# A change to a kernel

A Trainium2 kernel in raw Bass. Each change is traced through the code before it is run; then its result is given, and at the end why.

## The inputs

From the reference program:

~~~python
kernel_name = 'mk_xattn_seq_d2_seqx_r8_e36e69'
~~~

The reference program's inputs, by name, type and shape:

~~~text
x: float32 [64, 128, 128]
ctx_1024: float32 [64, 77, 128]
mask_Bx1xSxS2_fk0: float32 [64, 1, 128, 77]
L0_xattn_Wq: float32 [128, 128]
L0_xattn_bq: float32 [128]
L0_xattn_Wk: float32 [128, 128]
L0_xattn_bk: float32 [128]
L0_xattn_Wv: float32 [128, 128]
L0_xattn_bv: float32 [128]
L0_xattn_Wo: float32 [128, 128]
L0_xattn_bo: float32 [128]
L0_xattn_gamma: float32 [128]
L0_xattn_beta: float32 [128]
L1_xattn_attn_norm_w: float32 [128]
L1_xattn_to_qkv_w: float32 [128, 3072]
L1_xattn_to_out_w: float32 [1024, 128]
L1_xattn_persist_mem: float32 [16, 16, 64]
L1_xattn_mem_pool_norm_w: float32 [128]
L1_xattn_to_mem_tokens_w: float32 [128, 128]
L1_xattn_ff_norm_w: float32 [128]
L1_xattn_ff_w1: float32 [128, 682]
L1_xattn_ff_b1: float32 [682]
L1_xattn_ff_w2: float32 [341, 128]
L1_xattn_ff_b2: float32 [128]
~~~

## The kernel

This version passes the check below. Parts that the changes do not touch are left out, as marked.

~~~python
from contextlib import ExitStack
from functools import partial
import numpy as np
import concourse.bass as bass
from concourse import mybir
ALU = mybir.AluOpType
ACT = mybir.ActivationFunctionType
F32 = mybir.dt.float32
BF16 = mybir.dt.bfloat16
F32R = mybir.dt.float32r
AX_X = mybir.AxisListType.X
B, S, D = 64, 128, 128
S2 = 77
H = 16
HD0 = D // H
GROUP = 4
DH = 64
INNER = H * DH
PAIRS = H // 2
SEG = 64
NSEG = S // SEG
NPM, NM = 16, 16
PRE = 1 + NPM
KEYS = SEG + PRE
VW = DH + 1
DFF = 341
FCH = 3
FROWS = [128, 128, DFF - 256]
LN_EPS, RMS_EPS = 1e-5, 1.1920929e-07
CLAMP = 50.0
BANK = 512
NEG = -1e30
QK = ("q0", "k0", "q1", "k1")
def banks(ctx, nc, psum, stage, first_bank, n_banks, tasks, same_bank=()):
    names = [t[0] for t in tasks]
    steps_on = [n > 0 and name not in same_bank for n, name in enumerate(names)]
    place = [sum(steps_on[:n + 1]) % n_banks for n in range(len(names))]
    fills = [ctx.enter_context(nc.semaphore(f"{stage}_bank{first_bank + n}_filled")) for n in range(n_banks)]
    def in_bank_of(task):
        n = names.index(task)
        users = [m for m in range(len(names)) if place[m] == place[n]]
        return users, users.index(n)
    def at(task):
        return psum[:, first_bank + place[names.index(task)], :]
    def fill(task):
        return fills[place[names.index(task)]]
    def is_filled(task, seq):
        users, position = in_bank_of(task)
        return fill(task), seq * len(users) + (position + 1)
    def is_free(task, seq):
        users, position = in_bank_of(task)
        _, read, k, per_seq = tasks[users[position - 1]]
        if position > 0:
            return read, seq * per_seq + k
        return read, 0 if first(seq) else seq * per_seq + (k - per_seq)
    return at, fill, is_filled, is_free
def steps(semaphore, *names):
    return semaphore, lambda name, seq: seq * len(names) + (names.index(name) + 1)
def wait(eng, signal_count):
    signal, count = signal_count
    if not (isinstance(count, int) and count <= 0):
        eng.wait_ge(signal, count)
def passed(eng, signal):
    eng.sem_inc(signal, 1)
def first(seq):
    return isinstance(seq, int) and seq == 0
def build(nc, x, ctx_in, mask, Wq, bq, Wk, bk, Wv, bv, Wo, bo, gamma, beta, attn_norm_w, to_qkv_w,
          to_out_w, persist_mem, mem_pool_norm_w, to_mem_tokens_w, ff_norm_w, ff_w1, ff_b1, ff_w2, ff_b2,
          c_ident, c_rope, c_headmask, c_causal, c_shift, c_select, c_stack, out):
    with ExitStack() as ctx:
        def sb(name, shape, dt=F32):
            return ctx.enter_context(nc.sbuf_tensor(name, shape, dt))
        def sem(name):
            return ctx.enter_context(nc.semaphore(name))
        psum = ctx.enter_context(nc.psum_tensor("psum", [128, 8, BANK], F32))
        memv_dram = nc.dram_tensor("memv_dram", (B, INNER), F32, kind="Internal").ap()
        wq, wk, wv, wo = (sb(n, [D, D]) for n in ("wq", "wk", "wv", "wo"))
        wqkv = sb("wqkv", [D, 3 * INNER])
        wqkv_hi, wqkv_lo = (sb(n, [D, 3 * INNER], F32R) for n in ("wqkv_hi", "wqkv_lo"))
        wout = sb("wout", [128, PAIRS, D])
        wmem = sb("wmem", [D, D])
        w1 = sb("w1", [D, 2 * DFF])
        w2 = sb("w2", [128, FCH, D])
        cols = sb("cols", [128, 12])
        BQ, BK, BV, NW, PW, FW = range(6)
        ff_bias = sb("ff_bias", [128, 2, FCH])
        half_bg = sb("half_bg", [128, FCH])
        bo_rep, ga_rep, be_rep, b2_rep = (sb(n, [128, D]) for n in ("bo_rep", "ga_rep", "be_rep", "b2_rep"))
        ident = sb("ident", [128, 128])
        ident_b = sb("ident_b", [128, 128], BF16)
        rope = sb("rope", [128, 2, DH])
        headmask, head_bias = (sb(n, [128, 2, GROUP]) for n in ("headmask", "head_bias"))
        causal_b = sb("causal_b", [128, SEG], BF16)
        select_b = sb("select_b", [128, H * NSEG, KEYS], BF16)
        stack_b = sb("stack_b", [128, SEG], BF16)
        shift_b = sb("shift_b", [128, SEG], BF16)
# ... lines 97 to 109 left out
        VB = 4 * HD0 + 40
        v0 = sb("v0", [S2, 4, 4, VB])
# ... lines 112 to 125 left out
        qpad = sb("qpad", [128, PAIRS, NSEG, 2, SEG])
        kall = sb("kall", [128, PAIRS, NSEG, KEYS])
        memk = sb("memk", [128, B, PAIRS])
        vall = [sb(f"vall{s}", [KEYS, H * VW]) for s in range(NSEG)]
        mx = sb("mx", [128, PAIRS * NSEG])
        mt = sb("mt", [128, 2, 2, PAIRS * NSEG], BF16)
# ... lines 132 to 140 left out
        half_gate = sb("half_gate", [128, FCH, S])
        tanh_gate = sb("tanh_gate", [128, FCH, S])
        ug = sb("ug", [128, FCH, S])
        sT = sb("sT", [128, FCH, S])
        x1b = sb("x1b", [S, D])
        out_sb = sb("out_sb", [S, D])
        ctx_all = sb("ctx_all", [S2, B, D])
        stage = sb("stage", [128, H * NSEG * KEYS])
        stage2 = sb("stage2", [128, 3 * SEG])
        ones = sb("ones", [S2, 1])
        nhalf = sb("nhalf", [128, 1])
        pm_sb = sb("pm_sb", [NPM, INNER])
        pool_T = sb("pool_T", [D, B])
        pool_n = sb("pool_n", [B, 3, D])
        pool_st = sb("pool_st", [B, 4])
        pool_nT = sb("pool_nT", [D, B])
        memT = sb("memT", [D, B])
        memv = sb("memv", [B, INNER])
        w_in = sem("w_in")
        ctx_all_in = sem("ctx_all_in")
        pm_v_in = sem("pm_v_in")
        zeros_step = sem("zeros_step")
        zeros_set = sem("zeros_set")
        consts_cast = sem("consts_cast")
        setup_pe, setup_act, setup_dve, setup_pool = sem("setup_pe"), sem("setup_act"), sem("setup_dve"), sem("setup_pool")
        memv_stored = sem("memv_stored")
        dve_passed, pool_passed, sp_passed = sem("dve_passed"), sem("pool_passed"), sem("sp_passed")
# ... lines 168 to 187 left out
        xnT_hi_ready = sem("xnT_hi_ready")
# ... lines 189 to 225 left out
            *[(f"oT{t}", oT_ready, t + 1, 2) for t in range(2)], ("out", x1_ready, 1, 1), ("hnT", hnT_ready, 1, 1), ("gate", gate_ready, 1, 1), ("lin", sT_ready, 1, 1), ("down", out_ready, 1, 1)])
        cross_steps = steps(cross_step, "rden0", "rden1", "bn", "mean", "y")
        self_steps = steps(self_step, "hi", *[f"rden{t}" for t in range(4)])
        weight_loads = [
            (wq[:], Wq), (wk[:], Wk), (wv[:], Wv), (wo[:], Wo), (wqkv[:], to_qkv_w),
            (wout[:], to_out_w.rearrange("(c p) n -> p c n", p=128)), (wmem[:], to_mem_tokens_w), (w1[:], ff_w1),
            (w2[:, 0:2, :], ff_w2[0:256, :].rearrange("(c p) n -> p c n", p=128)), (w2[0:FROWS[2], 2, :], ff_w2[256:DFF, :]),
            (ident[:], c_ident), (rope[:], c_rope), (headmask[:].rearrange("p a b -> p (a b)"), c_headmask),
            (stage2[:, 0:SEG], c_causal), (stage2[:, SEG:2 * SEG], c_stack), (stage2[:, 2 * SEG:3 * SEG], c_shift),
            (stage[:], c_select), (pm_sb[:].rearrange("n (h d) -> n h d", h=H), persist_mem.rearrange("h n d -> n h d")),
        ]
        weight_loads += [(cols[:, n:n + 1], v.rearrange("(p a) -> p a", a=1))
                         for n, v in ((BQ, bq), (BK, bk), (BV, bv), (NW, attn_norm_w), (PW, mem_pool_norm_w), (FW, ff_norm_w))]
        for part in range(2):
            for c in range(FCH):
                lo = part * DFF + 128 * c
                weight_loads.append((ff_bias[0:FROWS[c], part, c:c + 1],
                                     ff_b1[lo:lo + FROWS[c]].rearrange("(p a) -> p a", a=1)))
        weight_loads += [(t[:], v.rearrange("(a n) -> a n", a=1).broadcast_to([128, D]))
                         for t, v in ((bo_rep, bo), (ga_rep, gamma), (be_rep, beta), (b2_rep, ff_b2))]
        WEIGHTS_IN = 16 * len(weight_loads)
        def columns(name):
            lo = INNER * (name[0] == "k") + BANK * int(name[1])
            return slice(lo, lo + BANK)
        block = ctx.enter_context(nc.Block())
        def pipeline(eng, body):
            body(0, None, None)
            body(1, 0, None)
            body(2, 1, 0)
            with eng.Fori(1, B - 2) as i:
                body(i + 2, i + 1, i)
            body(None, B - 1, B - 2)
            body(None, None, B - 1)
        @block.sync
        def _(sp):
            sp.dma_start(ctx_all[:], ctx_in.rearrange("b s d -> s b d")).then_inc(ctx_all_in, 16)
            for dst, src in weight_loads:
                sp.dma_start(dst, src).then_inc(w_in, 16)
            sp.wait_ge(zeros_set, 2)
            for s in range(NSEG):
                sp.dma_start(vall[s][SEG + 1:KEYS, 0:H * VW].rearrange("n (h w) -> n h w", h=H)[:, :, 0:DH],
                             persist_mem.rearrange("h n d -> n h d")).then_inc(pm_v_in, 16)
            sp.wait_ge(setup_act, 7)
            sp.dma_start(memv_dram, memv[:]).then_inc(memv_stored, 16)
            sp.wait_ge(memv_stored, 16)
            def store(f):
                sp.wait_ge(out_ready, f + 1)
                passed(sp, sp_passed)
                sp.dma_start(out[bass.ds(f, 1), :, :].rearrange("b s d -> (b s) d"), out_sb[:]).then_inc(out_stored, 16)
            def body(c, a, f):
                if c is not None:
                    if not first(c):
                        wait(sp, cross_filled("inT", c - 1))
                        passed(sp, sp_passed)
                    wait(sp, (xb_ready, c))
                    passed(sp, sp_passed)
                    sp.dma_start(x_sb[:], x[bass.ds(c, 1), :, :].rearrange("b s d -> (b s) d")).then_inc(inputs_in, 16)
                    sp.dma_start(ctx_sb[:], ctx_in[bass.ds(c, 1), :, :].rearrange("b s d -> (b s) d")).then_inc(inputs_in, 16)
                    sp.dma_start(mask_sb[:], mask[bass.ds(c, 1), :, :, :].rearrange("b u s k -> (b u s) k")).then_inc(inputs_in, 16)
                if a is not None:
                    if not first(a):
                        wait(sp, self_filled("pv3", a - 1))
                        passed(sp, sp_passed)
                    for s in range(NSEG):
                        sp.dma_start(vall[s][SEG:SEG + 1, 0:H * VW].rearrange("n (h w) -> n h w", h=H)[:, :, 0:DH],
                                     memv_dram[bass.ds(a, 1), :].rearrange("b (h d) -> b h d", h=H)).then_inc(memv_in, 16)
                if f is not None and not first(f):
                    store(f - 1)
            pipeline(sp, body)
            store(B - 1)
            sp.wait_ge(out_stored, 16 * B)
        @block.gpsimd
        def _(pool):
            for t in (*vall, qpad, v0, mt, half_gate, tanh_gate):
                nc.gpsimd.memset(t[:], 0.0).then_inc(zeros_step, 1)
            pool.wait_ge(zeros_step, 7)
            nc.gpsimd.memset(ones[:], 1.0)
            nc.gpsimd.memset(nhalf[:], -0.5)
            nc.gpsimd.memset(v0[:, :, :, 4 * HD0:5 * HD0], 1.0)
            for s in range(NSEG):
                nc.gpsimd.memset(vall[s][:, 0:H * VW].rearrange("n (h w) -> n h w", h=H)[:, :, DH:VW], 1.0).then_inc(zeros_step, 1)
            pool.wait_ge(zeros_step, 9)
            for s in range(NSEG):
                mem_col = vall[s][SEG:SEG + 1, 0:H * VW].rearrange("n (h w) -> n h w", h=H)[:, :, DH:VW]
                nc.gpsimd.memset(mem_col, float(NM)).then_inc(zeros_set, 1)
            pool.wait_ge(w_in, WEIGHTS_IN)
            pool.wait_ge(setup_dve, 3)
            nc.gpsimd.tensor_tensor(pool_st[:, 2:3], pool_st[:, 1:2], nhalf[0:B, :], ALU.pow).then_inc(setup_pool, 1)
            pool.wait_ge(setup_act, 7)
            def body(c, a, f):
                def rotated(name):
                    pool.wait_ge(rope_ready, a * 4 + (QK.index(name) + 1))
                    sl = columns(name)
                    nc.gpsimd.tensor_tensor(ra[:, sl], ra[:, sl], rb[:, sl], ALU.add).then_inc(rot_ready, 1)
                def lower(which):
                    rest, lo, width = ((q0T_rest, qmask_lo, S), (k0T_rest, kmask_lo, S2))[which]
                    return nc.gpsimd.tensor_tensor(lo[:], headmask[:, which, :].unsqueeze(2).broadcast_to([D, GROUP, width]),
                                                   rest[:].unsqueeze(1).broadcast_to([D, GROUP, width]), ALU.mult)
                if c is not None:
                    pool.wait_ge(qk0_ready, c + 1)
                    nc.gpsimd.tensor_tensor(q0T_rest[:], q0T[:], q0T_hi[:].bitcast(F32), ALU.subtract)
                    nc.gpsimd.tensor_tensor(k0T_rest[:], k0T[:], k0T_hi[:].bitcast(F32), ALU.subtract).then_inc(rest0_step, 1)
                    pool.wait_ge(rest0_step, c + 1)
                    lower(1)
                if f is not None:
                    pool.wait_ge(ms1_ready, f + 1)
                    nc.gpsimd.tensor_tensor(st1[:, 2:3], st1[:, 0:1], nhalf[:], ALU.pow).then_inc(rms1_ready, 1)
                if c is not None:
                    lower(0).then_inc(lo0_ready, 1)
                if a is not None:
                    for name in QK:
                        rotated(name)
                if a is not None:
                    if not first(a):
                        wait(pool, self_filled("score3", a - 1))
                    mk = memk[:, bass.ds(a, 1), :].rearrange("p b c -> p c b").unsqueeze(2).broadcast_to([128, PAIRS, NSEG, 1])
                    nc.gpsimd.tensor_copy(kall[:, :, :, SEG:SEG + 1], mk).then_inc(memk_ready, 1)
                if f is not None:
                    pool.wait_ge(gate_ready, f + 1)
                    wait(pool, (sT_ready, f))
                    nc.gpsimd.tensor_tensor(ug[:], tanh_gate[:], half_gate[:], ALU.mult).then_inc(tanh_step, 1)
                    pool.wait_ge(tanh_step, f + 1)
                    nc.gpsimd.tensor_tensor(ug[:], ug[:], half_gate[:], ALU.add).then_inc(silu_ready, 1)
                if c is not None:
                    pool.wait_ge(inputs_in, c * 48 + 48)
                    wait(pool, (xn_ready, c))
                    nc.gpsimd.tensor_tensor(xb[:], x_sb[:], bo_rep[:], ALU.add).then_inc(xb_ready, 1)
                if a is not None:
                    pool.wait_ge(xn_ready, a + 1)
                    wait(pool, (x1_ready, a))
                    passed(pool, pool_passed)
                    nc.gpsimd.tensor_scalar(y_keep[:], y[:], 1.0, 0.0, ALU.mult, ALU.add).then_inc(ykeep_ready, 1)
                if f is not None:
                    pool.wait_ge(x1_ready, f + 1)
                    wait(pool, (out_ready, f))
                    nc.gpsimd.tensor_tensor(x1b[:], x1[:], b2_rep[:], ALU.add).then_inc(x1b_ready, 1)
                if c is not None:
                    pool.wait_ge(var0_ready, c + 1)
                    nc.gpsimd.tensor_tensor(st0[:, 3:4], st0[:, 2:3], nhalf[:], ALU.pow).then_inc(rstd0_ready, 1)
                    pool.wait_ge(ms0_ready, c + 1)
                    nc.gpsimd.tensor_tensor(st0[:, 6:7], st0[:, 4:5], nhalf[:], ALU.pow).then_inc(rms0_ready, 1)
            pipeline(pool, body)
        @block.scalar
        def _(act):
            copy = lambda out, in_, **k: nc.scalar.activation(out, in_, ACT.Copy, **k)
            bank = lambda n: psum[:, n, :]
            act.wait_ge(w_in, WEIGHTS_IN)
            for n in range(FCH):
                nc.scalar.mul(half_bg[0:FROWS[n], n:n + 1], ff_bias[0:FROWS[n], 1, n:n + 1], 0.5)
            act.wait_ge(setup_pe, 1)
            copy(pool_T[:], bank(0)[:, 0:B], scale=1.0 / S2).then_inc(setup_act, 1)
            act.wait_ge(setup_pe, 3)
            copy(pool_nT[:], bank(2)[:, 0:B], scale=cols[:, PW:PW + 1]).then_inc(setup_act, 1)
            act.wait_ge(setup_pe, 4)
            copy(memT[:], bank(3)[:, 0:B]).then_inc(setup_act, 1)
            act.wait_ge(setup_pe, 5)
            copy(memk[:].rearrange("p b c -> p c b"), bank(4).rearrange("p (c b) -> p c b", c=PAIRS)).then_inc(setup_act, 1)
            for t in range(2):
                copy(memv[:, BANK * t:BANK * (t + 1)], bank(5 + t)[0:B, :], scale=float(NM)).then_inc(setup_act, 1)
            pk = bank(7)[:, 0:PAIRS * NPM].rearrange("p (c n) -> p c n", c=PAIRS)
            for s in range(NSEG):
                last = copy(kall[:, :, s, SEG + 1:KEYS], pk)
            last.then_inc(setup_act, 1)
            act.wait_ge(zeros_set, 2)
            def body(c, a, f):
                def values(t):
                    wait(act, self_filled(f"v{t}", a))
                    for s in range(NSEG):
                        dst = vall[s][0:SEG, VW * 8 * t:VW * 8 * (t + 1)].rearrange("n (h w) -> n h w", h=8)[:, :, 0:DH]
                        last = copy(dst, self_at(f"v{t}")[SEG * s:SEG * (s + 1), :].rearrange("n (h d) -> n h d", h=8))
                    last.then_inc(v_ready, 1)
                def turned(t):
                    wait(act, self_filled(f"q{t}T", a))
                    for h in range(2):
                        rows = slice(DH * h, DH * (h + 1))
                        last = copy(qpad[rows, 4 * t:4 * t + 4, :, h, :],
                                    self_at(f"q{t}T")[rows, :].rearrange("p (c s i) -> p c s i", c=4, s=NSEG))
                    last.then_inc(q_ready, 1)
                def heads(t):
                    wait(act, ff_filled(f"oT{t}", f))
                    copy(oT[:, 4 * t:4 * t + 4, :].rearrange("p c s -> p (c s)"), ff_at(f"oT{t}")).then_inc(oT_ready, 1)
                def exp_cross(t):
                    act.wait_ge(clip_ready, c * 4 + (t + 1))
                    zt = z0[:, 4 * t:4 * t + 4, :]
                    nc.scalar.activation(zt, zt, ACT.Exp, scale=float(HD0) ** -0.5).then_inc(exp0_ready, 1)
                if c is not None:
                    wait(act, cross_filled("inT", c))
                    wait(act, (z_ready, c * 4))
                    p = cross_at("inT")
                    copy(xT[:], p[:, 0:S])
# ... lines 416 to 435 left out
                if f is not None:
                    wait(act, ff_filled("hnT", f))
                    copy(hnT[:], ff_at("hnT")[:, 0:S], scale=cols[:, FW:FW + 1]).then_inc(hnT_ready, 1)
                if a is not None:
                    values(0)
                if f is not None:
                    wait(act, ff_filled("gate", f))
                    for n in range(FCH):
                        m = FROWS[n]
# ... lines 445 to 454 left out
                if a is not None:
                    turned(1)
                    values(1)
                    for t in range(4):
                        wait(act, self_filled(f"score{t}", a))
                        nc.scalar.activation(probs[:, 2 * t:2 * t + 2, :, :, :].rearrange("k c s h i -> k (c s h i)"),
                                             self_at(f"score{t}")[0:KEYS, :], ACT.Exp, scale=float(DH) ** -0.5).then_inc(probs_ready, 1)
                if c is not None:
                    wait(act, self_filled("xnT", c))
                    copy(xnT_hi[:], self_at("xnT")[:, 0:S], scale=cols[:, NW:NW + 1]).then_inc(xnT_hi_ready, 1)
            pipeline(act, body)
        @block.vector
        def _(dve):
            V = nc.vector
            def then(ins, steps_of, name, seq):
                semaphore, done = steps_of
                ins.then_inc(semaphore, 1)
                wait(dve, (semaphore, done(name, seq)))
            dve.wait_ge(w_in, WEIGHTS_IN)
            for which, bias in ((0, BQ), (1, BK)):
                V.tensor_scalar(head_bias[:, which, :], headmask[:, which, :], cols[:, bias:bias + 1], None, ALU.mult)
            V.tensor_copy(ident_b[:], ident[:])
            V.tensor_copy(causal_b[:], stage2[:, 0:SEG])
            V.tensor_copy(stack_b[:], stage2[:, SEG:2 * SEG])
            V.tensor_copy(shift_b[:], stage2[:, 2 * SEG:3 * SEG])
            V.tensor_copy(select_b[:].rearrange("p n k -> p (n k)"), stage[:])
            V.tensor_copy(wqkv_hi[:], wqkv[:]).then_inc(consts_cast, 1)
            dve.wait_ge(consts_cast, 1)
            V.tensor_tensor(wqkv_lo[:], wqkv[:], wqkv_hi[:].bitcast(F32), ALU.subtract).then_inc(consts_cast, 1)
            dve.wait_ge(setup_pe, 2)
            V.tensor_tensor(bo_rep[:], psum[:, 1, 256:256 + D], bo_rep[:], ALU.add)
            V.tensor_copy(pool_n[:, 0, :], psum[0:B, 1, 0:D]).then_inc(setup_dve, 1)
            dve.wait_ge(setup_dve, 1)
            V.tensor_tensor_reduce(out=pool_n[:, 1, :], in0=pool_n[:, 0, :], in1=pool_n[:, 0, :], scale=1.0, scalar=0.0,
                                   op0=ALU.mult, op1=ALU.add, accum_out=pool_st[:, 0:1]).then_inc(setup_dve, 1)
            dve.wait_ge(setup_dve, 2)
            V.tensor_scalar(pool_st[:, 1:2], pool_st[:, 0:1], 1.0 / D, RMS_EPS, ALU.mult, ALU.add).then_inc(setup_dve, 1)
            dve.wait_ge(setup_pool, 1)
            V.tensor_scalar(pool_n[:, 2, :], pool_n[:, 0, :], pool_st[:, 2:3], None, ALU.mult).then_inc(setup_dve, 1)
            dve.wait_ge(zeros_set, 2)
            def body(c, a, f):
                def rotary(name):
                    wait(dve, self_filled(name, a))
                    sl = columns(name)
                    p = self_at(name).rearrange("n (h d) -> n h d", h=8)
                    V.tensor_tensor(ra[:, sl].rearrange("n (h d) -> n h d", h=8), p,
                                    rope[:, 0, :].unsqueeze(1).broadcast_to([S, 8, DH]), ALU.mult)
                    p = self_at(name).rearrange("n (h e t) -> n h e t", h=8, t=2)[:, :, :, ::-1]
                    V.tensor_tensor(rb[:, sl].rearrange("n (h e t) -> n h e t", h=8, t=2), p,
                                    rope[:, 1, :].rearrange("n (e t) -> n e t", t=2).unsqueeze(1).broadcast_to([S, 8, DH // 2, 2]),
                                    ALU.mult).then_inc(rope_ready, 1)
                def masked(t):
                    wait(dve, cross_filled(f"score{t}", c))
                    V.tensor_tensor(z0[:, 4 * t:4 * t + 4, :], cross_at(f"score{t}")[0:S2, :].rearrange("k (h q) -> k h q", h=4),
                                    wT[:].unsqueeze(1).broadcast_to([S2, 4, S]), ALU.mult).then_inc(z_ready, 1)
                def clamped(t):
                    lim = CLAMP * float(HD0) ** 0.5
                    zt = z0[:, 4 * t:4 * t + 4, :]
                    dve.wait_ge(z_ready, c * 4 + (t + 1))
                    passed(dve, dve_passed)
                    V.tensor_scalar(zt, zt, lim, -lim, ALU.min, ALU.max).then_inc(clip_ready, 1)
                def context_sums(t):
                    wait(dve, cross_filled(f"pv{t}", c))
                    V.reciprocal(rden0[:, t, :], cross_at(f"pv{t}")[:, 0:S]).then_inc(cross_step, 1)
# ... lines 519 to 525 left out
                def normalised(t):
                    wait(dve, self_filled(f"pv{t}", a))
                    p = self_at(f"pv{t}")[:, 0:4 * VW].rearrange("n (h w) -> n h w", h=4)
                    then(V.reciprocal(rden1[:, 4 * t:4 * t + 4].unsqueeze(2), p[:, :, DH:VW]), self_steps, f"rden{t}", a)
                    V.tensor_tensor(o[:, 4 * t:4 * t + 4, :], p[:, :, 0:DH],
                                    rden1[:, 4 * t:4 * t + 4].unsqueeze(2).broadcast_to([S, 4, DH]), ALU.mult).then_inc(o_ready, 1)
# ... lines 532 to 602 left out
                    V.tensor_tensor(r0[:], cross_at("wo")[:, 0:D], xb[:], ALU.add).then_inc(r_ready, 1)
# ... lines 604 to 610 left out
                if c is not None:
# ... lines 612 to 616 left out
                    V.tensor_tensor_reduce(out=ysq[:], in0=y[:], in1=y[:], scale=1.0 / D, scalar=RMS_EPS, op0=ALU.mult, op1=ALU.add,
                                           accum_out=st0[:, 4:5]).then_inc(ms0_ready, 1)
                if f is not None:
                    wait(dve, ff_filled("down", f))
                    dve.wait_ge(x1b_ready, f + 1)
                    wait(dve, (out_stored, f * 16))
                    V.tensor_tensor(out_sb[:], ff_at("down")[:, 0:D], x1b[:], ALU.add).then_inc(out_ready, 1)
                if a is not None:
                    normalised(0)
                if c is not None:
                    if not first(c):
                        wait(dve, self_filled("xnT", c - 1))
                    dve.wait_ge(rms0_ready, c + 1)
                    V.tensor_scalar(xn[:], y[:], st0[:, 6:7], None, ALU.mult).then_inc(xn_ready, 1)
                if a is not None:
                    normalised(1)
                    normalised(2)
                if c is not None:
                    dve.wait_ge(xnT_hi_ready, c + 1)
                    V.scalar_tensor_tensor(out=xnT_lo[:], in0=self_at("xnT")[:, 0:S], scalar=cols[:, NW:NW + 1],
                                           in1=xnT_hi[:].bitcast(F32), op0=ALU.mult, op1=ALU.subtract).then_inc(xnT_lo_ready, 1)
                if a is not None:
                    normalised(3)
            pipeline(dve, body)
        @block.tensor
        def _(pe):
            mm = partial(nc.tensor.matmul, start=True, stop=True, skip_group_check=True)
            bank = lambda n: psum[:, n, :]
            pe.wait_ge(ctx_all_in, 16)
            pe.wait_ge(zeros_set, 2)
            for b in range(B):
                last = mm(bank(0)[:, b:b + 1], ctx_all[:, b, :], ones[:])
            last.then_inc(setup_pe, 1)
            pe.wait_ge(w_in, WEIGHTS_IN)
            pe.wait_ge(setup_act, 1)
            mm(bank(1)[:, 256:256 + D], cols[:, BV:BV + 1].broadcast_to([D, S]), wo[:])
            nc.tensor.transpose(bank(1)[0:B, 0:D], pool_T[:], ident[:]).then_inc(setup_pe, 1)
            pe.wait_ge(setup_dve, 4)
            nc.tensor.transpose(bank(2)[:, 0:B], pool_n[:, 2, :], ident[0:B, 0:B]).then_inc(setup_pe, 1)
            pe.wait_ge(setup_act, 2)
            mm(bank(3)[:, 0:B], wmem[:], pool_nT[:]).then_inc(setup_pe, 1)
            pe.wait_ge(setup_act, 3)
            for n in range(PAIRS):
                mm(bank(4)[:, B * n:B * (n + 1)], wqkv[:, INNER + 128 * n:INNER + 128 * (n + 1)], memT[:])
            for t in range(2):
                mm(bank(5 + t)[0:B, :], memT[:], wqkv[:, 2 * INNER + BANK * t:2 * INNER + BANK * (t + 1)])
            for n in range(PAIRS):
                last = nc.tensor.transpose(bank(7)[:, NPM * n:NPM * (n + 1)], pm_sb[:, 128 * n:128 * (n + 1)], ident[0:NPM, 0:NPM])
            last.then_inc(setup_pe, 1)
            pe.wait_ge(setup_act, 7)
            pe.wait_ge(consts_cast, 2)
            pe.wait_ge(pm_v_in, 16 * NSEG)
            q_upper = qpad[:].bitcast(BF16).rearrange("p c s h (i t) -> p c s h i t", t=2)[:, :, :, :, :, 1]
            k_upper = kall[:].bitcast(BF16).rearrange("p c s (k t) -> p c s k t", t=2)[:, :, :, :, 1]
            v0_flat = v0[:].rearrange("k g r w -> k (g r w)")
            def body(c, a, f):
                def project(name):
                    lo = INNER * "qkv".index(name[0]) + BANK * int(name[1])
                    wait(pe, self_free(name, a))
                    w = slice(lo, lo + BANK)
                    mm(self_at(name), xnT_hi[:], wqkv_hi[:, w], stop=False)
                    mm(self_at(name), xnT_hi[:], wqkv_lo[:, w], start=False, stop=False)
                    mm(self_at(name), xnT_lo[:], wqkv_hi[:, w], start=False).then_inc(self_fill(name), 1)
                def cross_scores(t):
                    wait(pe, cross_free(f"score{t}", c))
# ... lines 682 to 684 left out
                    mm(out, kmask_hi[:, t, :], q_lo, start=False, stop=False)
                    mm(out, kmask_lo[:, t, :], q_hi, start=False).then_inc(cross_fill(f"score{t}"), 1)
                def weigh_cross(t):
                    wait(pe, cross_free(f"pv{t}", c))
# ... lines 689 to 703 left out
                def scores(t):
                    wait(pe, self_free(f"score{t}", a))
                    for n in range(4):
                        pair, s = 2 * t + n // 2, n % 2
                        mm(self_at(f"score{t}")[0:KEYS, 128 * n:128 * (n + 1)], kall[:, pair, s, :],
                           qpad[:, pair, s, :, :].rearrange("p h i -> p (h i)"), start=n == 0, stop=False)
# ... lines 710 to 716 left out
                def weigh(t):
                    for n in range(4):
                        pair, h = 2 * t + n // 2, n % 2
                        for s in range(NSEG):
                            w = VW * (4 * t + n)
                            last = mm(self_at(f"pv{t}")[SEG * s:SEG * (s + 1), VW * n:VW * (n + 1)],
                                      probs[:, pair, s, h, :], vall[s][:, w:w + VW])
                    last.then_inc(self_fill(f"pv{t}"), 1)
# ... lines 725 to 819 left out
                if c is not None:
                    pe.wait_ge(c0T_ready, c * 2 + 2)
                    mm(cross_at("wo")[:, 0:D], c0T[:], wo[:]).then_inc(cross_fill("wo"), 1)
                if a is not None:
                    scores(3)
# ... lines 825 to 840 left out
                if c is not None:
                    wait(pe, self_free("xnT", c))
                    pe.wait_ge(xn_ready, c + 1)
                    nc.tensor.transpose(self_at("xnT")[:, 0:S], xn[:], ident[:]).then_inc(self_fill("xnT"), 1)
                if a is not None:
                    pe.wait_ge(probs_ready, a * 4 + 4)
                    weigh(3)
            pipeline(pe, body)
    return nc
def constants():
    f = np.float32
    inv = (f(1.0) / f(10000.0) ** (np.arange(0, DH, 2, dtype=f) / f(DH))).astype(f)
    ang = (np.arange(S, dtype=f)[:, None] * inv[None, :]).astype(f).astype(np.float64)
    cos, sin = np.cos(ang), np.sin(ang)
    rope = np.stack([np.repeat(cos, 2, 1), np.stack([-sin, sin], -1).reshape(S, DH)], 1).astype(f)
    head = np.arange(D)[:, None] // HD0
    headmask = np.concatenate([head % GROUP == np.arange(GROUP), head // GROUP == np.arange(GROUP)], 1).astype(f)
    i = np.arange(SEG)
    causal = np.tile(np.where(i[None, :] > i[:, None], NEG, 0.0), (2, 1)).astype(f)
    stack = np.tile(np.eye(SEG), (2, 1)).astype(f)
    shift = np.concatenate([np.zeros((64, SEG)), np.where(i[:, None] > i[None, :], NEG, 0.0)]).astype(f)
    select = np.zeros((128, H, NSEG, KEYS), f)
    for s in range(NSEG):
        for part in range(2):
            for h in range(H):
                select[h % 2 * 32 + part * 16 + h // 2 * NSEG + s, h, s, :] = 1.0
    for j in range(SEG):
        select[64 + j, :, :, j] = 1.0
    return {"c_ident": np.eye(128, dtype=f), "c_rope": rope, "c_headmask": headmask, "c_causal": causal,
            "c_shift": shift, "c_select": select.reshape(128, -1), "c_stack": stack}
INPUTS = ["x", "ctx_1024", "mask_Bx1xSxS2_fk0"] + [f"L0_xattn_{n}" for n in ("Wq", "bq", "Wk", "bk", "Wv", "bv", "Wo", "bo", "gamma", "beta")] + [
    f"L1_xattn_{n}" for n in ("attn_norm_w", "to_qkv_w", "to_out_w", "persist_mem", "mem_pool_norm_w", "to_mem_tokens_w",
                              "ff_norm_w", "ff_w1", "ff_b1", "ff_w2", "ff_b2")]
def kernel(**inputs):
# ... lines 875 to 878 left out
    for name, value in [(n, inputs[n]) for n in INPUTS] + list(constants().items()):
        value = np.ascontiguousarray(value)
        arrays[f"in_{name}"] = value
        args.append(nc.dram_tensor(f"in_{name}", value.shape, mybir.dt.from_np(value.dtype), kind="ExternalInput").ap())
    out = nc.dram_tensor("out", (B, S, D), F32, kind="ExternalOutput").ap()
# ... lines 884 to 886 left out
~~~

## The check

Each version is built for the chip and then run in the instruction-level simulator with its race detector on. The run must end, and the outputs must be finite and agree with the reference within bounds. A version can fail by a data race, a semaphore race, a deadlock, NaN or inf, wrong values, a read of memory that it has not written, or a refusal by the build. The simulator fills memory that was never written with NaN and refuses most reads of bytes that still belong to an earlier tile. The race detector takes semaphore waits and drains, with what follows from them, as order. Queue order serves between TensorE's matmuls and transposes, except in the row-tile case below; on another engine it does not order a compute instruction's write after an earlier compute instruction's read, whatever the distance. It also counts as data races, when nothing orders them, two engines on one PSUM bank and 32-partition quadrant, reads included; two matmuls from different row tiles of one tiling mode into one bank and quadrant; and two Pool instructions in which different Q7 cores both read or both write the same 16 partitions, the cores being counted from each operand's start partition. A wait on an engine's compute instruction covers its earlier compute instructions. Most reads of SBUF or PSUM bytes last written under another tensor's name are refused, padding included.

## Change 1, to the kernel above

~~~diff
--- before.py
+++ after.py
@@ -30,6 +30,7 @@
 CLAMP = 50.0
 BANK = 512
 NEG = -1e30
+CHUNKS = 4
 QK = ("q0", "k0", "q1", "k1")
 def banks(ctx, nc, psum, stage, first_bank, n_banks, tasks, same_bank=()):
     names = [t[0] for t in tasks]
@@ -144,23 +145,26 @@
         sT = sb("sT", [128, FCH, S])
         x1b = sb("x1b", [S, D])
         out_sb = sb("out_sb", [S, D])
-        ctx_all = sb("ctx_all", [S2, B, D])
+        HALF = (S2 + 1) // 2
+        ctx_all = sb("ctx_all", [2 * B, HALF, D])
+        ctx_sums = sb("ctx_sums", [2 * B, CHUNKS + 1, D])
         stage = sb("stage", [128, H * NSEG * KEYS])
         stage2 = sb("stage2", [128, 3 * SEG])
-        ones = sb("ones", [S2, 1])
         nhalf = sb("nhalf", [128, 1])
         pm_sb = sb("pm_sb", [NPM, INNER])
-        pool_T = sb("pool_T", [D, B])
         pool_n = sb("pool_n", [B, 3, D])
         pool_st = sb("pool_st", [B, 4])
         pool_nT = sb("pool_nT", [D, B])
         memT = sb("memT", [D, B])
         memv = sb("memv", [B, INNER])
+        cross_w_in = sem("cross_w_in")
         w_in = sem("w_in")
-        ctx_all_in = sem("ctx_all_in")
+        ctx_all_in = [sem(f"ctx_all{k}_in") for k in range(CHUNKS)]
+        ctx_sums_step = sem("ctx_sums_step")
         pm_v_in = sem("pm_v_in")
         zeros_step = sem("zeros_step")
         zeros_set = sem("zeros_set")
+        wqkv_hi_ready = sem("wqkv_hi_ready")
         consts_cast = sem("consts_cast")
         setup_pe, setup_act, setup_dve, setup_pool = sem("setup_pe"), sem("setup_act"), sem("setup_dve"), sem("setup_pool")
         memv_stored = sem("memv_stored")
@@ -226,30 +230,33 @@
             *[(f"oT{t}", oT_ready, t + 1, 2) for t in range(2)], ("out", x1_ready, 1, 1), ("hnT", hnT_ready, 1, 1), ("gate", gate_ready, 1, 1), ("lin", sT_ready, 1, 1), ("down", out_ready, 1, 1)])
         cross_steps = steps(cross_step, "rden0", "rden1", "bn", "mean", "y")
         self_steps = steps(self_step, "hi", *[f"rden{t}" for t in range(4)])
+        columns_loads = lambda *pairs: [(cols[:, n:n + 1], v.rearrange("(p a) -> p a", a=1)) for n, v in pairs]
+        row_loads = lambda *pairs: [(t[:], v.rearrange("(a n) -> a n", a=1).broadcast_to([128, D])) for t, v in pairs]
+        cross_loads = [(ident[:], c_ident), (wq[:], Wq), (wk[:], Wk), (wv[:], Wv),
+                       *columns_loads((BQ, bq), (BK, bk), (BV, bv), (NW, attn_norm_w)), (headmask[:].rearrange("p a b -> p (a b)"), c_headmask),
+                       (wo[:], Wo), *row_loads((bo_rep, bo), (ga_rep, gamma), (be_rep, beta))]
         weight_loads = [
-            (wq[:], Wq), (wk[:], Wk), (wv[:], Wv), (wo[:], Wo), (wqkv[:], to_qkv_w),
-            (wout[:], to_out_w.rearrange("(c p) n -> p c n", p=128)), (wmem[:], to_mem_tokens_w), (w1[:], ff_w1),
+            (wqkv[:], to_qkv_w), *columns_loads((PW, mem_pool_norm_w), (FW, ff_norm_w)), (wmem[:], to_mem_tokens_w),
+            (stage2[:, 0:SEG], c_causal), (stage2[:, SEG:2 * SEG], c_stack), (stage2[:, 2 * SEG:3 * SEG], c_shift),
+            (pm_sb[:].rearrange("n (h d) -> n h d", h=H), persist_mem.rearrange("h n d -> n h d")),
+            (rope[:], c_rope), (stage[:], c_select), (wout[:], to_out_w.rearrange("(c p) n -> p c n", p=128)), (w1[:], ff_w1),
             (w2[:, 0:2, :], ff_w2[0:256, :].rearrange("(c p) n -> p c n", p=128)), (w2[0:FROWS[2], 2, :], ff_w2[256:DFF, :]),
-            (ident[:], c_ident), (rope[:], c_rope), (headmask[:].rearrange("p a b -> p (a b)"), c_headmask),
-            (stage2[:, 0:SEG], c_causal), (stage2[:, SEG:2 * SEG], c_stack), (stage2[:, 2 * SEG:3 * SEG], c_shift),
-            (stage[:], c_select), (pm_sb[:].rearrange("n (h d) -> n h d", h=H), persist_mem.rearrange("h n d -> n h d")),
+            *row_loads((b2_rep, ff_b2)),
         ]
-        weight_loads += [(cols[:, n:n + 1], v.rearrange("(p a) -> p a", a=1))
-                         for n, v in ((BQ, bq), (BK, bk), (BV, bv), (NW, attn_norm_w), (PW, mem_pool_norm_w), (FW, ff_norm_w))]
         for part in range(2):
             for c in range(FCH):
                 lo = part * DFF + 128 * c
                 weight_loads.append((ff_bias[0:FROWS[c], part, c:c + 1],
                                      ff_b1[lo:lo + FROWS[c]].rearrange("(p a) -> p a", a=1)))
-        weight_loads += [(t[:], v.rearrange("(a n) -> a n", a=1).broadcast_to([128, D]))
-                         for t, v in ((bo_rep, bo), (ga_rep, gamma), (be_rep, beta), (b2_rep, ff_b2))]
-        WEIGHTS_IN = 16 * len(weight_loads)
+        CROSS_WEIGHTS_IN, WEIGHTS_IN = 16 * len(cross_loads), 16 * len(weight_loads)
+        chunk = [slice(HALF * k // CHUNKS, HALF * (k + 1) // CHUNKS) for k in range(CHUNKS)]
         def columns(name):
             lo = INNER * (name[0] == "k") + BANK * int(name[1])
             return slice(lo, lo + BANK)
         block = ctx.enter_context(nc.Block())
-        def pipeline(eng, body):
+        def pipeline(eng, body, rest_of_setup):
             body(0, None, None)
+            rest_of_setup()
             body(1, 0, None)
             body(2, 1, 0)
             with eng.Fori(1, B - 2) as i:
@@ -258,16 +265,21 @@
             body(None, None, B - 1)
         @block.sync
         def _(sp):
-            sp.dma_start(ctx_all[:], ctx_in.rearrange("b s d -> s b d")).then_inc(ctx_all_in, 16)
-            for dst, src in weight_loads:
-                sp.dma_start(dst, src).then_inc(w_in, 16)
-            sp.wait_ge(zeros_set, 2)
-            for s in range(NSEG):
-                sp.dma_start(vall[s][SEG + 1:KEYS, 0:H * VW].rearrange("n (h w) -> n h w", h=H)[:, :, 0:DH],
-                             persist_mem.rearrange("h n d -> n h d")).then_inc(pm_v_in, 16)
-            sp.wait_ge(setup_act, 7)
-            sp.dma_start(memv_dram, memv[:]).then_inc(memv_stored, 16)
-            sp.wait_ge(memv_stored, 16)
+            for dst, src in cross_loads:
+                sp.dma_start(dst, src).then_inc(cross_w_in, 16)
+            def rest_of_setup():
+                for k, tokens in enumerate(chunk):
+                    for half in range(2):
+                        n = min(tokens.stop, S2 - HALF * half) - tokens.start
+                        lo = HALF * half + tokens.start
+                        sp.dma_start(ctx_all[B * half:B * (half + 1), tokens.start:tokens.start + n, :],
+                                     ctx_in[:, lo:lo + n, :]).then_inc(ctx_all_in[k], 16)
+                for dst, src in weight_loads:
+                    sp.dma_start(dst, src).then_inc(w_in, 16)
+                sp.wait_ge(zeros_set, 3)
+                for s in range(NSEG):
+                    sp.dma_start(vall[s][SEG + 1:KEYS, 0:H * VW].rearrange("n (h w) -> n h w", h=H)[:, :, 0:DH],
+                                 persist_mem.rearrange("h n d -> n h d")).then_inc(pm_v_in, 16)
             def store(f):
                 sp.wait_ge(out_ready, f + 1)
                 passed(sp, sp_passed)
@@ -283,7 +295,11 @@
                     sp.dma_start(ctx_sb[:], ctx_in[bass.ds(c, 1), :, :].rearrange("b s d -> (b s) d")).then_inc(inputs_in, 16)
                     sp.dma_start(mask_sb[:], mask[bass.ds(c, 1), :, :, :].rearrange("b u s k -> (b u s) k")).then_inc(inputs_in, 16)
                 if a is not None:
-                    if not first(a):
+                    if first(a):
+                        sp.wait_ge(setup_act, 6)
+                        sp.dma_start(memv_dram, memv[:]).then_inc(memv_stored, 16)
+                        sp.wait_ge(memv_stored, 16)
+                    else:
                         wait(sp, self_filled("pv3", a - 1))
                         passed(sp, sp_passed)
                     for s in range(NSEG):
@@ -291,27 +307,28 @@
                                      memv_dram[bass.ds(a, 1), :].rearrange("b (h d) -> b h d", h=H)).then_inc(memv_in, 16)
                 if f is not None and not first(f):
                     store(f - 1)
-            pipeline(sp, body)
+            pipeline(sp, body, rest_of_setup)
             store(B - 1)
             sp.wait_ge(out_stored, 16 * B)
         @block.gpsimd
         def _(pool):
-            for t in (*vall, qpad, v0, mt, half_gate, tanh_gate):
+            nc.gpsimd.memset(nhalf[:], -0.5)
+            for t in (v0, *vall, qpad, mt, half_gate, tanh_gate):
                 nc.gpsimd.memset(t[:], 0.0).then_inc(zeros_step, 1)
             pool.wait_ge(zeros_step, 7)
-            nc.gpsimd.memset(ones[:], 1.0)
-            nc.gpsimd.memset(nhalf[:], -0.5)
-            nc.gpsimd.memset(v0[:, :, :, 4 * HD0:5 * HD0], 1.0)
+            nc.gpsimd.memset(v0[:, :, :, 4 * HD0:5 * HD0], 1.0).then_inc(zeros_set, 1)
             for s in range(NSEG):
                 nc.gpsimd.memset(vall[s][:, 0:H * VW].rearrange("n (h w) -> n h w", h=H)[:, :, DH:VW], 1.0).then_inc(zeros_step, 1)
             pool.wait_ge(zeros_step, 9)
             for s in range(NSEG):
                 mem_col = vall[s][SEG:SEG + 1, 0:H * VW].rearrange("n (h w) -> n h w", h=H)[:, :, DH:VW]
                 nc.gpsimd.memset(mem_col, float(NM)).then_inc(zeros_set, 1)
-            pool.wait_ge(w_in, WEIGHTS_IN)
-            pool.wait_ge(setup_dve, 3)
-            nc.gpsimd.tensor_tensor(pool_st[:, 2:3], pool_st[:, 1:2], nhalf[0:B, :], ALU.pow).then_inc(setup_pool, 1)
-            pool.wait_ge(setup_act, 7)
+            pool.wait_ge(setup_dve, 1)
+            def rest_of_setup():
+                pool.wait_ge(setup_dve, 4)
+                nc.gpsimd.tensor_tensor(pool_st[:, 1:2], pool_st[:, 0:1], nhalf[0:B, :], ALU.pow).then_inc(setup_pool, 1)
+                pool.wait_ge(w_in, WEIGHTS_IN)
+                pool.wait_ge(setup_act, 6)
             def body(c, a, f):
                 def rotated(name):
                     pool.wait_ge(rope_ready, a * 4 + (QK.index(name) + 1))
@@ -364,29 +381,31 @@
                     nc.gpsimd.tensor_tensor(st0[:, 3:4], st0[:, 2:3], nhalf[:], ALU.pow).then_inc(rstd0_ready, 1)
                     pool.wait_ge(ms0_ready, c + 1)
                     nc.gpsimd.tensor_tensor(st0[:, 6:7], st0[:, 4:5], nhalf[:], ALU.pow).then_inc(rms0_ready, 1)
-            pipeline(pool, body)
+            pipeline(pool, body, rest_of_setup)
         @block.scalar
         def _(act):
             copy = lambda out, in_, **k: nc.scalar.activation(out, in_, ACT.Copy, **k)
             bank = lambda n: psum[:, n, :]
-            act.wait_ge(w_in, WEIGHTS_IN)
-            for n in range(FCH):
-                nc.scalar.mul(half_bg[0:FROWS[n], n:n + 1], ff_bias[0:FROWS[n], 1, n:n + 1], 0.5)
-            act.wait_ge(setup_pe, 1)
-            copy(pool_T[:], bank(0)[:, 0:B], scale=1.0 / S2).then_inc(setup_act, 1)
-            act.wait_ge(setup_pe, 3)
-            copy(pool_nT[:], bank(2)[:, 0:B], scale=cols[:, PW:PW + 1]).then_inc(setup_act, 1)
-            act.wait_ge(setup_pe, 4)
-            copy(memT[:], bank(3)[:, 0:B]).then_inc(setup_act, 1)
-            act.wait_ge(setup_pe, 5)
-            copy(memk[:].rearrange("p b c -> p c b"), bank(4).rearrange("p (c b) -> p c b", c=PAIRS)).then_inc(setup_act, 1)
-            for t in range(2):
-                copy(memv[:, BANK * t:BANK * (t + 1)], bank(5 + t)[0:B, :], scale=float(NM)).then_inc(setup_act, 1)
-            pk = bank(7)[:, 0:PAIRS * NPM].rearrange("p (c n) -> p c n", c=PAIRS)
-            for s in range(NSEG):
-                last = copy(kall[:, :, s, SEG + 1:KEYS], pk)
-            last.then_inc(setup_act, 1)
-            act.wait_ge(zeros_set, 2)
+            act.wait_ge(cross_w_in, CROSS_WEIGHTS_IN)
+            act.wait_ge(setup_dve, 1)
+            act.wait_ge(zeros_set, 3)
+            def rest_of_setup():
+                act.wait_ge(w_in, WEIGHTS_IN)
+                copy(wqkv_hi[:], wqkv[:]).then_inc(wqkv_hi_ready, 1)
+                for n in range(FCH):
+                    nc.scalar.mul(half_bg[0:FROWS[n], n:n + 1], ff_bias[0:FROWS[n], 1, n:n + 1], 0.5)
+                act.wait_ge(setup_pe, 3)
+                copy(pool_nT[:], bank(4)[:, 0:B], scale=cols[:, PW:PW + 1]).then_inc(setup_act, 1)
+                act.wait_ge(setup_pe, 4)
+                copy(memT[:], bank(5)[:, 0:B]).then_inc(setup_act, 1)
+                act.wait_ge(setup_pe, 5)
+                copy(memk[:].rearrange("p b c -> p c b"), bank(6).rearrange("p (c b) -> p c b", c=PAIRS)).then_inc(setup_act, 1)
+                for t in range(2):
+                    copy(memv[:, BANK * t:BANK * (t + 1)], bank((7, 2)[t])[0:B, :], scale=float(NM)).then_inc(setup_act, 1)
+                pk = bank(3)[:, 0:PAIRS * NPM].rearrange("p (c n) -> p c n", c=PAIRS)
+                for s in range(NSEG):
+                    last = copy(kall[:, :, s, SEG + 1:KEYS], pk)
+                last.then_inc(setup_act, 1)
             def body(c, a, f):
                 def values(t):
                     wait(act, self_filled(f"v{t}", a))
@@ -462,7 +481,7 @@
                 if c is not None:
                     wait(act, self_filled("xnT", c))
                     copy(xnT_hi[:], self_at("xnT")[:, 0:S], scale=cols[:, NW:NW + 1]).then_inc(xnT_hi_ready, 1)
-            pipeline(act, body)
+            pipeline(act, body, rest_of_setup)
         @block.vector
         def _(dve):
             V = nc.vector
@@ -470,28 +489,35 @@
                 semaphore, done = steps_of
                 ins.then_inc(semaphore, 1)
                 wait(dve, (semaphore, done(name, seq)))
-            dve.wait_ge(w_in, WEIGHTS_IN)
+            dve.wait_ge(cross_w_in, CROSS_WEIGHTS_IN)
             for which, bias in ((0, BQ), (1, BK)):
                 V.tensor_scalar(head_bias[:, which, :], headmask[:, which, :], cols[:, bias:bias + 1], None, ALU.mult)
-            V.tensor_copy(ident_b[:], ident[:])
-            V.tensor_copy(causal_b[:], stage2[:, 0:SEG])
-            V.tensor_copy(stack_b[:], stage2[:, SEG:2 * SEG])
-            V.tensor_copy(shift_b[:], stage2[:, 2 * SEG:3 * SEG])
-            V.tensor_copy(select_b[:].rearrange("p n k -> p (n k)"), stage[:])
-            V.tensor_copy(wqkv_hi[:], wqkv[:]).then_inc(consts_cast, 1)
-            dve.wait_ge(consts_cast, 1)
-            V.tensor_tensor(wqkv_lo[:], wqkv[:], wqkv_hi[:].bitcast(F32), ALU.subtract).then_inc(consts_cast, 1)
-            dve.wait_ge(setup_pe, 2)
-            V.tensor_tensor(bo_rep[:], psum[:, 1, 256:256 + D], bo_rep[:], ALU.add)
-            V.tensor_copy(pool_n[:, 0, :], psum[0:B, 1, 0:D]).then_inc(setup_dve, 1)
-            dve.wait_ge(setup_dve, 1)
-            V.tensor_tensor_reduce(out=pool_n[:, 1, :], in0=pool_n[:, 0, :], in1=pool_n[:, 0, :], scale=1.0, scalar=0.0,
-                                   op0=ALU.mult, op1=ALU.add, accum_out=pool_st[:, 0:1]).then_inc(setup_dve, 1)
-            dve.wait_ge(setup_dve, 2)
-            V.tensor_scalar(pool_st[:, 1:2], pool_st[:, 0:1], 1.0 / D, RMS_EPS, ALU.mult, ALU.add).then_inc(setup_dve, 1)
-            dve.wait_ge(setup_pool, 1)
-            V.tensor_scalar(pool_n[:, 2, :], pool_n[:, 0, :], pool_st[:, 2:3], None, ALU.mult).then_inc(setup_dve, 1)
-            dve.wait_ge(zeros_set, 2)
+            dve.wait_ge(setup_pe, 1)
+            V.tensor_tensor(bo_rep[:], psum[:, 2, 256:256 + D], bo_rep[:], ALU.add).then_inc(setup_dve, 1)
+            dve.wait_ge(zeros_set, 3)
+            V.memset(ctx_all[B:2 * B, S2 - HALF:HALF, :], 0.0).then_inc(ctx_sums_step, 1)
+            dve.wait_ge(ctx_sums_step, 1)
+            for k, tokens in enumerate(chunk):
+                dve.wait_ge(ctx_all_in[k], 32)
+                V.reduce_sum(ctx_sums[:, k, :], ctx_all[:, tokens, :].rearrange("p s d -> p d s"), AX_X).then_inc(ctx_sums_step, 1)
+            dve.wait_ge(ctx_sums_step, CHUNKS + 1)
+            V.reduce_sum(ctx_sums[:, CHUNKS, :], ctx_sums[:, 0:CHUNKS, :].rearrange("p s d -> p d s"), AX_X).then_inc(setup_dve, 1)
+            def rest_of_setup():
+                dve.wait_ge(setup_pe, 2)
+                V.tensor_scalar(pool_n[:, 0, :], psum[0:B, 3, 0:D], 1.0 / S2, None, ALU.mult).then_inc(setup_dve, 1)
+                dve.wait_ge(setup_dve, 3)
+                V.tensor_tensor_reduce(out=pool_n[:, 1, :], in0=pool_n[:, 0, :], in1=pool_n[:, 0, :], scale=1.0 / D, scalar=RMS_EPS,
+                                       op0=ALU.mult, op1=ALU.add, accum_out=pool_st[:, 0:1]).then_inc(setup_dve, 1)
+                dve.wait_ge(setup_pool, 1)
+                V.tensor_scalar(pool_n[:, 2, :], pool_n[:, 0, :], pool_st[:, 1:2], None, ALU.mult).then_inc(setup_dve, 1)
+                dve.wait_ge(w_in, WEIGHTS_IN)
+                dve.wait_ge(wqkv_hi_ready, 1)
+                V.tensor_tensor(wqkv_lo[:], wqkv[:], wqkv_hi[:].bitcast(F32), ALU.subtract)
+                V.tensor_copy(ident_b[:], ident[:])
+                V.tensor_copy(causal_b[:], stage2[:, 0:SEG])
+                V.tensor_copy(stack_b[:], stage2[:, SEG:2 * SEG])
+                V.tensor_copy(shift_b[:], stage2[:, 2 * SEG:3 * SEG])
+                V.tensor_copy(select_b[:].rearrange("p n k -> p (n k)"), stage[:]).then_inc(consts_cast, 1)
             def body(c, a, f):
                 def rotary(name):
                     wait(dve, self_filled(name, a))
@@ -637,35 +663,32 @@
                                            in1=xnT_hi[:].bitcast(F32), op0=ALU.mult, op1=ALU.subtract).then_inc(xnT_lo_ready, 1)
                 if a is not None:
                     normalised(3)
-            pipeline(dve, body)
+            pipeline(dve, body, rest_of_setup)
         @block.tensor
         def _(pe):
             mm = partial(nc.tensor.matmul, start=True, stop=True, skip_group_check=True)
             bank = lambda n: psum[:, n, :]
-            pe.wait_ge(ctx_all_in, 16)
-            pe.wait_ge(zeros_set, 2)
-            for b in range(B):
-                last = mm(bank(0)[:, b:b + 1], ctx_all[:, b, :], ones[:])
-            last.then_inc(setup_pe, 1)
-            pe.wait_ge(w_in, WEIGHTS_IN)
-            pe.wait_ge(setup_act, 1)
-            mm(bank(1)[:, 256:256 + D], cols[:, BV:BV + 1].broadcast_to([D, S]), wo[:])
-            nc.tensor.transpose(bank(1)[0:B, 0:D], pool_T[:], ident[:]).then_inc(setup_pe, 1)
-            pe.wait_ge(setup_dve, 4)
-            nc.tensor.transpose(bank(2)[:, 0:B], pool_n[:, 2, :], ident[0:B, 0:B]).then_inc(setup_pe, 1)
-            pe.wait_ge(setup_act, 2)
-            mm(bank(3)[:, 0:B], wmem[:], pool_nT[:]).then_inc(setup_pe, 1)
-            pe.wait_ge(setup_act, 3)
-            for n in range(PAIRS):
-                mm(bank(4)[:, B * n:B * (n + 1)], wqkv[:, INNER + 128 * n:INNER + 128 * (n + 1)], memT[:])
-            for t in range(2):
-                mm(bank(5 + t)[0:B, :], memT[:], wqkv[:, 2 * INNER + BANK * t:2 * INNER + BANK * (t + 1)])
-            for n in range(PAIRS):
-                last = nc.tensor.transpose(bank(7)[:, NPM * n:NPM * (n + 1)], pm_sb[:, 128 * n:128 * (n + 1)], ident[0:NPM, 0:NPM])
-            last.then_inc(setup_pe, 1)
-            pe.wait_ge(setup_act, 7)
-            pe.wait_ge(consts_cast, 2)
-            pe.wait_ge(pm_v_in, 16 * NSEG)
+            pe.wait_ge(cross_w_in, CROSS_WEIGHTS_IN)
+            mm(bank(2)[:, 256:256 + D], cols[:, BV:BV + 1].broadcast_to([D, S]), wo[:]).then_inc(setup_pe, 1)
+            def rest_of_setup():
+                pe.wait_ge(w_in, WEIGHTS_IN)
+                pe.wait_ge(setup_dve, 2)
+                mm(bank(3)[0:B, 0:D], stage2[:, SEG:2 * SEG], ctx_sums[:, CHUNKS, :]).then_inc(setup_pe, 1)
+                pe.wait_ge(setup_dve, 5)
+                nc.tensor.transpose(bank(4)[:, 0:B], pool_n[:, 2, :], ident[0:B, 0:B]).then_inc(setup_pe, 1)
+                pe.wait_ge(setup_act, 1)
+                mm(bank(5)[:, 0:B], wmem[:], pool_nT[:]).then_inc(setup_pe, 1)
+                pe.wait_ge(setup_act, 2)
+                for n in range(PAIRS):
+                    mm(bank(6)[:, B * n:B * (n + 1)], wqkv[:, INNER + 128 * n:INNER + 128 * (n + 1)], memT[:])
+                for t in range(2):
+                    mm(bank((7, 2)[t])[0:B, :], memT[:], wqkv[:, 2 * INNER + BANK * t:2 * INNER + BANK * (t + 1)])
+                for n in range(PAIRS):
+                    last = nc.tensor.transpose(bank(3)[:, NPM * n:NPM * (n + 1)], pm_sb[:, 128 * n:128 * (n + 1)], ident[0:NPM, 0:NPM])
+                last.then_inc(setup_pe, 1)
+                pe.wait_ge(setup_act, 6)
+                pe.wait_ge(consts_cast, 1)
+                pe.wait_ge(pm_v_in, 16 * NSEG)
             q_upper = qpad[:].bitcast(BF16).rearrange("p c s h (i t) -> p c s h i t", t=2)[:, :, :, :, :, 1]
             k_upper = kall[:].bitcast(BF16).rearrange("p c s (k t) -> p c s k t", t=2)[:, :, :, :, 1]
             v0_flat = v0[:].rearrange("k g r w -> k (g r w)")
@@ -845,7 +868,7 @@
                 if a is not None:
                     pe.wait_ge(probs_ready, a * 4 + 4)
                     weigh(3)
-            pipeline(pe, body)
+            pipeline(pe, body, rest_of_setup)
     return nc
 def constants():
     f = np.float32
~~~

### Trace

1. Hunks in order.
- `CHUNKS = 4` is added.
- `ctx_all` becomes `[128, 39, 128]`, `ctx_sums` `[128, 5, 128]` is new, and `ones` and `pool_T` go. New semaphores are `cross_w_in`, `ctx_all_in[0..3]`, `ctx_sums_step` and `wqkv_hi_ready`.
- Loads split into `cross_loads` and `weight_loads`.
- `pipeline` calls `rest_of_setup()` after `body(0, None, None)`.
- SP: load order and the place of the `memv` store.
- Pool: memset order, `zeros_set` now reaches 3, `pool_st` columns shift.
- ACT: no `pool_T`; it now writes `wqkv_hi`; banks 4, 5, 6, 7, 2, 3.
- DVE: sums on Vector, casts moved after body 0.
- PE: bias product in bank 2, `stack` matmul in bank 3.

2. Space and names. `ctx_all` was 64·128·4 = 32768 bytes per partition and is now 39·512 = 19968; `ctx_sums` adds 2560. The total falls. No printed line still reads `ones` or `pool_T`. Seven semaphores are new and one is replaced, a net growth of six.

3. Context chunks. `chunk` is 0:9, 9:19, 19:29, 29:39. For half 0, n = 9, 10, 10, 10. For half 1, S2 − 39 = 38, so n = 9, 10, 10, 9, and the last source is tokens 68:77, exactly the end. Token column 38 of partitions 64..127 gets no DMA. Is it read unwritten? The last reduction reads 29:39 on all partitions, but `V.memset(ctx_all[B:2 * B, S2 - HALF:HALF, :], 0.0)` writes exactly column 38 there, and `dve.wait_ge(ctx_sums_step, 1)` follows. Every byte is written, with no overlap between memset and DMA.

4. DMA counts. Each `ctx_all_in[k]` receives 16 from each of two DMAs, and the wait is for 32, their full total. The DMA page's warning about intermediate values on a shared semaphore does not apply. The weight semaphores likewise are awaited only at 16 times their list length.

5. Sums. Each reduction has input viewed `[128, 128, n]` and output `[128, 128]`, over the free axis, legal for Vector. The final one reads slots 0..3 and writes slot 4 after `ctx_sums_step >= 5`: one memset plus four reductions. On PE, `stage2[:, SEG:2 * SEG]` is `c_stack`, two stacked 64-identities, K = 128 and M = 64. The output row b is partition b plus partition 64+b, both batch b. Scaling by 1/77 then gives the mean; the layout `[B, D]` matches `pool_n`.

6. RMS. The reduction now has `scale=1.0 / D, scalar=RMS_EPS`, the same form as the `ysq` statement in the passing body. Its output in `pool_st[:, 0:1]` is mean square plus epsilon. Pool writes `pool_st[:, 1:2]` after `setup_dve >= 4`. The numbers are 1 bias, 2 sums, 3 mean, 4 square sum, 5 normalised. DVE's multiplication reads column 1 after `setup_pool >= 1`. PE waits for 5 before transposing. All counts agree.

7. ACT and PE counts. `setup_pe`: bias 1, stack product 2, transpose 3, `wmem` 4, last transpose 5. ACT waits 3, 4, 5. `setup_act`: `pool_nT` 1, `memT` 2, `memk` 3, `memv` 4 and 5, `kall` 6. PE waits 1, 2, 6; Pool and SP wait 6. No stale 7 remains.

8. Is there a cycle? DVE waits for context chunks before its body 0, while SP issues them after its own body 0. SP's trip 0 has `wait(sp, (xb_ready, c))` with count 0, which emits nothing, and `first(c)` skips the other wait. SP therefore reaches the chunk loads freely. DVE also waits for `setup_pe >= 1`, which PE gives after `cross_w_in` alone. Pool finishes its memsets before waiting for `setup_dve >= 1`. ACT waits for both and is needed by neither. The start has no cycle.

9. After body 0: ACT casts `wqkv_hi` from `w_in` alone, before its first `setup_pe` wait; DVE needs that only after writing `pool_n[:, 2, :]`. PE needs `pm_v_in >= 32`, issued by SP within its setup after `zeros_set >= 3`. SP reaches `setup_act >= 6` after trip 1's input loads, whose `xb_ready` comes from Pool's body 0. This drains.

10. Zeros. The first loop makes seven increments, `v0` included, then two column memsets make nine. `zeros_set` is one for `v0`'s ones plus two. ACT and DVE wait for 3 before body 0. PE's own `zeros_set` wait is gone. It reads `v0` in `weigh_cross`, partly left out; the wait there is not visible. Pool's `nhalf` memset precedes instructions covered by `zeros_step >= 9`.

11. Weights used by trip 0. `ident`, `headmask`, `BQ, BK, BV, NW`, `wo` and the layer-norm rows are in `cross_loads`. ACT's `setup_dve >= 1` also covers `head_bias`, written earlier on DVE. Pool gets `headmask` and finished `bo_rep` through that same wait. `FW`, `rope`, `b2_rep` appear only in printed `a` or `f` work, after `w_in`. Whether an unseen part of `c` work reads `ident_b` is left out.

12. Bank 2. DVE reads the bias product and increments `setup_dve` 1 before its body 0. The later `memv` product goes there after PE has `setup_dve >= 5` and `setup_act >= 2`. Both come after DVE's and ACT's body 0, hence after `xnT_lo` and `xnT_hi` read their bank. Ordered.

13. Bank 3 is tighter. PE writes it after only `setup_dve >= 2`, which DVE raises before body 0. PE's last act in trip 0 is the `xnT` transpose, whose readers, `xnT_hi` and `xnT_lo`, may still be running. Would `xnT` be in bank 3? The `banks` call for self is left out. A first task takes place 0, its first bank. All earlier cross results precede `xn_ready`, which the transpose awaited. So the only conflict needs `xnT` in bank 3, which no printed line shows.

14. Bank 3 again: DVE reads the mean, then PE's `pm_sb` transposes overwrite it after `setup_dve >= 5`. ACT reads after `setup_pe >= 5`. Banks 4 to 7 are each written once and read before `setup_act` 6, which PE awaits before trip 1.

15. Casts. `wqkv_hi` is an ACT write to F32R, as `xnT_hi` already is. DVE subtracts after `wqkv_hi_ready`. The final `select_b` copy raises `consts_cast` to 1, covering `wqkv_lo` and the other copies. `half_bg` is read by ACT much later, after `setup_pe >= 4`, which follows from `setup_act` 1, issued behind it.

16. SP stores `memv` after `setup_act >= 6` and waits for 16 before loading row `SEG`; only trip a = 0 is a Python zero, so the loop does not repeat it.

17. No fault is established. The riskiest access is the bank 3 stack product beside the `xnT` reads, closed only by `xnT` being elsewhere; the riskiest access visible in full, column 38 of `ctx_all`, is closed by the memset and its wait. A pass is the forecast.

Verdict before the run: it passes the check (chance of passing: 83 in 100).

### Result

The version passed the check.

## Why change 1 passed

A near version failed with a data race:

~~~text
RaceCondition: Single-core race (core 0)
READ(cols) without proper synchronization with prior op WRITE(cols) that updates w_in to 32, but this READ only waited on w_in >= 0. The prior op is SDMA packets on HWDGE queue of SP (qSPDynamicHW) engines 0,1,2,3,4,5,6,7,8,9,10,11,12,13,14,15 (#24 on engine 0).
Prior Instruction I-77 :  SP DMACopy out=[dt.float32@cols_set+3:[[12, 128], [1, 1]]] in=[dt.float32@in_L1_xattn_attn_norm_w_set:[[1, 128], [1, 1]]] queue=qSPDynamicHW mode=Copy oob_is_err=True cce_op=AluOpType.bypass single_packet=False ant_dge_precooked=True  update:S[w_in]+=16
[cut]
~~~

From that version to this one:

~~~diff
--- before.py
+++ after.py
@@ -234,8 +234,8 @@
         row_loads = lambda *pairs: [(t[:], v.rearrange("(a n) -> a n", a=1).broadcast_to([128, D])) for t, v in pairs]
         cross_loads = [(ident[:], c_ident), (wq[:], Wq), (wk[:], Wk), (wv[:], Wv),
-                       *columns_loads((BQ, bq), (BK, bk), (BV, bv)), (headmask[:].rearrange("p a b -> p (a b)"), c_headmask),
+                       *columns_loads((BQ, bq), (BK, bk), (BV, bv), (NW, attn_norm_w)), (headmask[:].rearrange("p a b -> p (a b)"), c_headmask),
                        (wo[:], Wo), *row_loads((bo_rep, bo), (ga_rep, gamma), (be_rep, beta))]
         weight_loads = [
-            (wqkv[:], to_qkv_w), *columns_loads((NW, attn_norm_w), (PW, mem_pool_norm_w), (FW, ff_norm_w)), (wmem[:], to_mem_tokens_w),
+            (wqkv[:], to_qkv_w), *columns_loads((PW, mem_pool_norm_w), (FW, ff_norm_w)), (wmem[:], to_mem_tokens_w),
             (stage2[:, 0:SEG], c_causal), (stage2[:, SEG:2 * SEG], c_stack), (stage2[:, 2 * SEG:3 * SEG], c_shift),
             (pm_sb[:].rearrange("n (h d) -> n h d", h=H), persist_mem.rearrange("h n d -> n h d")),
~~~

Splitting the setup means that `cross_w_in` is the only weight-load semaphore awaited before trip 0, so every weight that the `c` work reads must be in `cross_loads`. The easiest to miss is column `NW` of `cols`. It is the self-attention norm weight, yet it is read in `c` work: ACT's `copy(xnT_hi[:], self_at("xnT")[:, 0:S], scale=cols[:, NW:NW + 1])` and DVE's `scalar_tensor_tensor` into `xnT_lo`. Both run in `body(0, None, None)`, before `rest_of_setup()` waits for `w_in`.

What keeps it right is `*columns_loads((BQ, bq), (BK, bk), (BV, bv), (NW, attn_norm_w))` in `cross_loads`, with ACT's and DVE's `wait_ge(cross_w_in, CROSS_WEIGHTS_IN)`.

The near version loaded `NW` second in `weight_loads`. Its message names that write: `cols_set+3` from `attn_norm_w`, taking `w_in` to 32, against a read that waited on `w_in >= 0`. The message does not show the reader; it is likely one of those two instructions. The rule is on the DMA page, and the message fits it: the full completion count on the DMA's semaphore shows that its data landed, an intermediate value does not. In the earlier kernel, `act.wait_ge(w_in, WEIGHTS_IN)` and the same DVE wait, ahead of the pipeline, protected both reads.

On a chip. No chip run of this version is shown, and a pass in the simulator leaves that open.

The trace in hindsight. The forecast was right. Step 11 decided it: it lists `NW` among the `cross_loads` columns used by trip 0, but does not quote the two reads or single them out as the riskiest. Step 17 instead picked bank 3 and column 38 of `ctx_all`.

The count in step 2 stands: `cross_w_in`, four `ctx_all_in`, `ctx_sums_step` and `wqkv_hi_ready` are seven new semaphores, and one old `ctx_all_in` goes, a net of six.

Steps 10, 11 and 13 rested partly on left-out lines: `weigh_cross`, unseen `c` work and the self `banks` call. The pass settles those three doubts for the simulator only.

To carry over. When loads are split so that the first trip starts on an early group, list every weight that the first trip's instructions read, whichever layer the weight belongs to. Check that each one's DMA is counted on a semaphore that those engines await before that trip, themselves or, as Pool does here with `setup_dve`, through the increment of an engine that has awaited it.
